# Attention step schedule: row-maximum work paced by size, with a cap on how far it runs ahead of the scores

A Trainium2 kernel in raw Bass, reviewed for correctness before it was run.

## The reference

~~~python
import numpy as np
import jax
import jax.numpy as jnp
def _softmax(x, axis=-1):
    return jax.nn.softmax(x, axis=axis)
def _gelu(x):
    return jax.nn.gelu(x, approximate=True)
def _silu(x):
    return jax.nn.silu(x)
def _sigmoid(x):
    return jax.nn.sigmoid(x)
def _layernorm(x, axis=-1, eps=1e-05):
    m = jnp.mean(x, axis=axis, keepdims=True)
    v = jnp.var(x, axis=axis, keepdims=True)
    return (x - m) / jnp.sqrt(v + eps)
def _scatter_add(tgt, idx, src, axis=0):
    return tgt.at[idx].add(src)
def _segment_sum(src, seg, n):
    return jax.ops.segment_sum(src, seg, n)
kernel_name = 'mk_early_fusion_d1_tok_img256_r4_47b9ef'
def setup_inputs(seed: int=0):
    np.random.seed(seed)
    _w = jnp.asarray
    def _rec_inputs():
        import jax
        import jax.numpy as jnp
        _rk = jax.random.key(seed)
        x = 7.22013e-05 + 1.00017 * jax.random.normal(jax.random.fold_in(_rk, 1), (2, 64, 64, 64), jnp.float32)
        txt = 0.00220843 + 2.0805 * jax.random.normal(jax.random.fold_in(_rk, 2), (2, 77, 64), jnp.float32)
        return (x, txt)
    x, txt = _rec_inputs()
    def _L0_tok_setup():
        import jax, jax.numpy as jnp
        import numpy as np
        K = 3
        PAD = (K - 1) // 2
        BN_EPS = 1e-05
        def _unfold(x):
            b, c, h, w = x.shape
            xp = jnp.pad(x, ((0, 0), (0, 0), (PAD, PAD), (PAD, PAD)))
            shifts = [xp[:, :, i:i + h, j:j + w] for i in range(K) for j in range(K)]
            return jnp.stack(shifts, axis=2)
        key = jax.random.key(seed)
        ks = jax.random.split(key, 4)
        b, c, h, w = (8, 64, 64, 64)
        cr = c // 4
        x = jax.random.normal(ks[0], (b, c, h, w), dtype=jnp.float32)
        conv1_w = jax.random.normal(ks[1], (cr, c), dtype=jnp.float32) * (1.0 / np.sqrt(c))
        conv1_b = jnp.zeros((cr,), dtype=jnp.float32)
        bn_gamma = jnp.ones((cr,), dtype=jnp.float32)
        bn_beta = jnp.zeros((cr,), dtype=jnp.float32)
        bn_mean = jnp.zeros((cr,), dtype=jnp.float32)
        bn_var = jnp.ones((cr,), dtype=jnp.float32)
        conv2_w = jax.random.normal(ks[2], (K * K, cr), dtype=jnp.float32) * (1.0 / np.sqrt(cr))
        conv2_b = jnp.zeros((K * K,), dtype=jnp.float32)
        return {'x': x, 'conv1_w': conv1_w, 'conv1_b': conv1_b, 'bn_gamma': bn_gamma, 'bn_beta': bn_beta, 'bn_mean': bn_mean, 'bn_var': bn_var, 'conv2_w': conv2_w, 'conv2_b': conv2_b}
    _L0_tok_all = _L0_tok_setup()
    _L0_tok_in = {k: v for k, v in _L0_tok_all.items() if k in ('conv1_w', 'conv1_b', 'bn_gamma', 'bn_beta', 'bn_mean', 'bn_var', 'conv2_w', 'conv2_b')}
    del _L0_tok_all
    def _L0_attn_setup():
        import jax, jax.numpy as jnp
        import numpy as np
        import math
        PI = math.pi
        def _encode_phase(x, w1, b1, w2, b2):
            h = jnp.tanh(jnp.einsum('bld,ed->ble', x, w1) + b1)
            return jnp.tanh(jnp.einsum('bld,kd->blk', h, w2) + b2) * PI
        key = jax.random.key(seed)
        ks = jax.random.split(key, 12)
        B, L, D, K = (2, 512, 64, 32)
        s = 0.02
        return {'x': jax.random.normal(ks[0], (B, L, D), dtype=jnp.float32), 'kw1': jax.random.normal(ks[1], (D, D), dtype=jnp.float32) * s, 'kb1': jnp.zeros((D,), dtype=jnp.float32), 'kw2': jax.random.normal(ks[2], (K, D), dtype=jnp.float32) * s, 'kb2': jnp.zeros((K,), dtype=jnp.float32), 'qw1': jax.random.normal(ks[3], (D, D), dtype=jnp.float32) * s, 'qb1': jnp.zeros((D,), dtype=jnp.float32), 'qw2': jax.random.normal(ks[4], (K, D), dtype=jnp.float32) * s, 'qb2': jnp.zeros((K,), dtype=jnp.float32), 'vw': jax.random.normal(ks[5], (D, D), dtype=jnp.float32) * s, 'vb': jnp.zeros((D,), dtype=jnp.float32)}
    _L0_attn_all = _L0_attn_setup()
    _L0_attn_in = {k: v for k, v in _L0_attn_all.items() if k in ('kw1', 'kb1', 'kw2', 'kb2', 'qw1', 'qb1', 'qw2', 'qb2', 'vw', 'vb')}
    del _L0_attn_all
    def _L0_ffn_setup():
        import jax, jax.numpy as jnp
        import numpy as np
        B, S, H, NH, NE = (4, 256, 64, 4, 4)
        D = H // NH
        EPS = 1e-08
        def layernorm(x, g, b):
            m = jnp.mean(x, axis=-1, keepdims=True)
            v = jnp.mean((x - m) ** 2, axis=-1, keepdims=True)
            return (x - m) / jnp.sqrt(v + EPS) * g + b
        key = jax.random.key(seed)
        ks = jax.random.split(key, 18)
        sc = 0.05
        return {'x': jax.random.normal(ks[0], (B, S, H), jnp.float32), 'hl_w': jax.random.normal(ks[1], (NH, D, H), jnp.float32) * sc, 'hl_b': jax.random.normal(ks[2], (NH, D), jnp.float32) * sc, 'wq': jax.random.normal(ks[3], (NH, NE, D, D), jnp.float32) * sc, 'wk': jax.random.normal(ks[4], (NH, D, D), jnp.float32) * sc, 'wv': jax.random.normal(ks[5], (NH, D, D), jnp.float32) * sc, 'gate_w': jax.random.normal(ks[6], (NH, NE, NE * D), jnp.float32) * sc, 'gate_b': jax.random.normal(ks[7], (NH, NE), jnp.float32) * sc, 'ln_g': jnp.ones((D,), jnp.float32), 'ln_b': jnp.zeros((D,), jnp.float32), 'fc1_w': jax.random.normal(ks[8], (D, D), jnp.float32) * sc, 'fc1_b': jax.random.normal(ks[9], (D,), jnp.float32) * sc, 'fc2_w': jax.random.normal(ks[10], (D, D), jnp.float32) * sc, 'fc2_b': jax.random.normal(ks[11], (D,), jnp.float32) * sc, 'fnorm_g': jnp.ones((D,), jnp.float32), 'fnorm_b': jnp.zeros((D,), jnp.float32), 'fgate_w': jax.random.normal(ks[12], (NH, H), jnp.float32) * sc}
    _L0_ffn_all = _L0_ffn_setup()
    _L0_ffn_in = {k: v for k, v in _L0_ffn_all.items() if k in ('hl_w', 'hl_b', 'wq', 'wk', 'wv', 'gate_w', 'gate_b', 'ln_g', 'ln_b', 'fc1_w', 'fc1_b', 'fc2_w', 'fc2_b', 'fnorm_g', 'fnorm_b', 'fgate_w')}
    del _L0_ffn_all
    return {'x': x, 'txt': txt, 'L0_tok_conv1_w': _L0_tok_in['conv1_w'], 'L0_tok_conv1_b': _L0_tok_in['conv1_b'], 'L0_tok_bn_gamma': _L0_tok_in['bn_gamma'], 'L0_tok_bn_beta': _L0_tok_in['bn_beta'], 'L0_tok_bn_mean': _L0_tok_in['bn_mean'], 'L0_tok_bn_var': _L0_tok_in['bn_var'], 'L0_tok_conv2_w': _L0_tok_in['conv2_w'], 'L0_tok_conv2_b': _L0_tok_in['conv2_b'], 'L0_attn_kw1': _L0_attn_in['kw1'], 'L0_attn_kb1': _L0_attn_in['kb1'], 'L0_attn_kw2': _L0_attn_in['kw2'], 'L0_attn_kb2': _L0_attn_in['kb2'], 'L0_attn_qw1': _L0_attn_in['qw1'], 'L0_attn_qb1': _L0_attn_in['qb1'], 'L0_attn_qw2': _L0_attn_in['qw2'], 'L0_attn_qb2': _L0_attn_in['qb2'], 'L0_attn_vw': _L0_attn_in['vw'], 'L0_attn_vb': _L0_attn_in['vb'], 'L0_ffn_hl_w': _L0_ffn_in['hl_w'], 'L0_ffn_hl_b': _L0_ffn_in['hl_b'], 'L0_ffn_wq': _L0_ffn_in['wq'], 'L0_ffn_wk': _L0_ffn_in['wk'], 'L0_ffn_wv': _L0_ffn_in['wv'], 'L0_ffn_gate_w': _L0_ffn_in['gate_w'], 'L0_ffn_gate_b': _L0_ffn_in['gate_b'], 'L0_ffn_ln_g': _L0_ffn_in['ln_g'], 'L0_ffn_ln_b': _L0_ffn_in['ln_b'], 'L0_ffn_fc1_w': _L0_ffn_in['fc1_w'], 'L0_ffn_fc1_b': _L0_ffn_in['fc1_b'], 'L0_ffn_fc2_w': _L0_ffn_in['fc2_w'], 'L0_ffn_fc2_b': _L0_ffn_in['fc2_b'], 'L0_ffn_fnorm_g': _L0_ffn_in['fnorm_g'], 'L0_ffn_fnorm_b': _L0_ffn_in['fnorm_b'], 'L0_ffn_fgate_w': _L0_ffn_in['fgate_w']}
def reference(x, txt, L0_tok_conv1_w, L0_tok_conv1_b, L0_tok_bn_gamma, L0_tok_bn_beta, L0_tok_bn_mean, L0_tok_bn_var, L0_tok_conv2_w, L0_tok_conv2_b, L0_attn_kw1, L0_attn_kb1, L0_attn_kw2, L0_attn_kb2, L0_attn_qw1, L0_attn_qb1, L0_attn_qw2, L0_attn_qb2, L0_attn_vw, L0_attn_vb, L0_ffn_hl_w, L0_ffn_hl_b, L0_ffn_wq, L0_ffn_wk, L0_ffn_wv, L0_ffn_gate_w, L0_ffn_gate_b, L0_ffn_ln_g, L0_ffn_ln_b, L0_ffn_fc1_w, L0_ffn_fc1_b, L0_ffn_fc2_w, L0_ffn_fc2_b, L0_ffn_fnorm_g, L0_ffn_fnorm_b, L0_ffn_fgate_w):
    import jax
    import jax.numpy as jnp
    def _L0_tok_ref(x, conv1_w, conv1_b, bn_gamma, bn_beta, bn_mean, bn_var, conv2_w, conv2_b):
        import jax, jax.numpy as jnp
        import numpy as np
        K = 3
        PAD = (K - 1) // 2
        BN_EPS = 1e-05
        def _unfold(x):
            b, c, h, w = x.shape
            xp = jnp.pad(x, ((0, 0), (0, 0), (PAD, PAD), (PAD, PAD)))
            shifts = [xp[:, :, i:i + h, j:j + w] for i in range(K) for j in range(K)]
            return jnp.stack(shifts, axis=2)
        b, c, h, w = x.shape
        y = jnp.einsum('oc,bchw->bohw', conv1_w, x) + conv1_b[None, :, None, None]
        y = (y - bn_mean[None, :, None, None]) * (bn_gamma[None, :, None, None] * jax.lax.rsqrt(bn_var + BN_EPS)[None, :, None, None]) + bn_beta[None, :, None, None]
        y = jax.nn.relu(y)
        wdyn = jnp.einsum('ok,bkhw->bohw', conv2_w, y) + conv2_b[None, :, None, None]
        patches = _unfold(x)
        out = jnp.einsum('bckhw,bkhw->bchw', patches, wdyn)
        return out.reshape(b, h * w, c)
    def _L0_attn_ref(x, kw1, kb1, kw2, kb2, qw1, qb1, qw2, qb2, vw, vb):
        import jax, jax.numpy as jnp
        import numpy as np
        import math
        PI = math.pi
        def _encode_phase(x, w1, b1, w2, b2):
            h = jnp.tanh(jnp.einsum('bld,ed->ble', x, w1) + b1)
            return jnp.tanh(jnp.einsum('bld,kd->blk', h, w2) + b2) * PI
        B, L, D = x.shape
        key_phase = _encode_phase(x, kw1, kb1, kw2, kb2)
        query_phase = _encode_phase(x, qw1, qb1, qw2, qb2)
        K = key_phase.shape[-1]
        value = jnp.einsum('bld,ed->ble', x, vw) + vb
        cos_k = jnp.cos(key_phase)[..., None]
        sin_k = jnp.sin(key_phase)[..., None]
        v_exp = value[:, :, None, :]
        mem_real = jnp.cumsum(cos_k * v_exp, axis=1)
        mem_imag = jnp.cumsum(sin_k * v_exp, axis=1)
        cos_q = jnp.cos(query_phase)[..., None]
        sin_q = jnp.sin(query_phase)[..., None]
        retrieved = jnp.sum(mem_real * cos_q + mem_imag * sin_q, axis=2)
        positions = jnp.arange(1, L + 1, dtype=x.dtype)
        norm = jnp.sqrt(positions * K)[None, :, None]
        return retrieved / norm
    def _L0_ffn_ref(x, hl_w, hl_b, wq, wk, wv, gate_w, gate_b, ln_g, ln_b, fc1_w, fc1_b, fc2_w, fc2_b, fnorm_g, fnorm_b, fgate_w):
        import jax, jax.numpy as jnp
        import numpy as np
        B, S, H, NH, NE = (4, 256, 64, 4, 4)
        D = H // NH
        EPS = 1e-08
        def layernorm(x, g, b):
            m = jnp.mean(x, axis=-1, keepdims=True)
            v = jnp.mean((x - m) ** 2, axis=-1, keepdims=True)
            return (x - m) / jnp.sqrt(v + EPS) * g + b
        b, s, h = x.shape
        nh, d, _ = wk.shape
        ne = wq.shape[1]
        sx = jnp.einsum('bsh,ndh->bnsd', x, hl_w) + hl_b[None, :, None, :]
        pad = sx == 0
        q = jnp.einsum('bnsd,neod->bneso', sx, wq)
        k = jnp.einsum('bnsd,nod->bnso', sx, wk)
        v = jnp.einsum('bnsd,nod->bnso', sx, wv)
        causal = jnp.where(jnp.tril(jnp.ones((s, s), bool)), 0.0, -jnp.inf).astype(x.dtype)
        scores = jnp.einsum('bnesd,bntd->bnest', q, k) * d ** 0.5 + causal
        att = jax.nn.softmax(scores, axis=-1)
        qkv = jnp.einsum('bnest,bntd->bnesd', att, v)
        qkv = jnp.where(pad[:, :, None], 0.0, qkv)
        out = jnp.transpose(qkv, (0, 1, 3, 2, 4)).reshape(b, nh, s, ne * d)
        gs = jax.nn.softmax(jnp.einsum('bnsf,nef->bnse', out, gate_w) + gate_b[None, :, None, :], axis=-1)
        mixed = jnp.einsum('bnsed,bnse->bnsd', out.reshape(b, nh, s, ne, d), gs)
        resid = sx[jnp.arange(nh), jnp.arange(nh)]
        hn = layernorm(mixed + resid, ln_g, ln_b)
        f_n = jnp.transpose(hn, (0, 2, 1, 3)).reshape(b, s, h)
        fx = f_n.reshape(b, s, nh, d)
        pm = fx == 0
        hx = jnp.where(pm, 0.0, fx @ fc1_w.T + fc1_b)
        hx = jax.nn.relu(hx)
        hx = jnp.where(pm, 0.0, hx @ fc2_w.T + fc2_b)
        hx = layernorm(hx + fx, fnorm_g, fnorm_b)
        fout = hx.reshape(b, s, h)
        fg = jax.nn.softmax(fout @ fgate_w.T, axis=-1)
        return (fout.reshape(b, s, nh, d) * fg[..., None]).reshape(b, s, h)
    h = _L0_tok_ref(x, L0_tok_conv1_w, L0_tok_conv1_b, L0_tok_bn_gamma, L0_tok_bn_beta, L0_tok_bn_mean, L0_tok_bn_var, L0_tok_conv2_w, L0_tok_conv2_b)
    h = jnp.concatenate([h, txt], axis=1)
    h = h + _L0_attn_ref(_layernorm(h, axis=-1), L0_attn_kw1, L0_attn_kb1, L0_attn_kw2, L0_attn_kb2, L0_attn_qw1, L0_attn_qb1, L0_attn_qw2, L0_attn_qb2, L0_attn_vw, L0_attn_vb)
    h = h + _L0_ffn_ref(_layernorm(h, axis=-1), L0_ffn_hl_w, L0_ffn_hl_b, L0_ffn_wq, L0_ffn_wk, L0_ffn_wv, L0_ffn_gate_w, L0_ffn_gate_b, L0_ffn_ln_g, L0_ffn_ln_b, L0_ffn_fc1_w, L0_ffn_fc1_b, L0_ffn_fc2_w, L0_ffn_fc2_b, L0_ffn_fnorm_g, L0_ffn_fnorm_b, L0_ffn_fgate_w)
    return h
_drawn_inputs = setup_inputs
def setup_inputs(seed=0):
    import zlib
    import numpy as np
    out = dict(_drawn_inputs(seed))
    spreads = {'L0_tok_conv1_b': (0.0, 0.8),
     'L0_tok_bn_gamma': (1.0, 0.6),
     'L0_tok_bn_beta': (0.0, 0.528),
     'L0_tok_bn_mean': (0.0, 0.8),
     'L0_tok_bn_var': (1.0, 0.6),
     'L0_tok_conv2_b': (0.0, 0.8),
     'L0_attn_kb1': (0.0, 0.8),
     'L0_attn_kb2': (0.0, 0.1),
     'L0_attn_qb1': (0.0, 0.8),
     'L0_attn_qb2': (0.0, 0.1),
     'L0_attn_vb': (0.0, 0.1),
     'L0_ffn_ln_g': (1.0, 0.6),
     'L0_ffn_ln_b': (0.0, 0.8),
     'L0_ffn_fnorm_g': (1.0, 0.6),
     'L0_ffn_fnorm_b': (0.0, 0.8)}
    factors = {'txt': 5.023,
     'L0_attn_kw1': 8.0,
     'L0_attn_kw2': 8.0,
     'L0_attn_qw1': 8.0,
     'L0_attn_qw2': 8.0,
     'L0_ffn_hl_w': 4.727,
     'L0_ffn_hl_b': 8.0,
     'L0_ffn_wq': 8.0,
     'L0_ffn_wk': 8.0,
     'L0_ffn_wv': 8.0,
     'L0_ffn_gate_w': 8.0,
     'L0_ffn_gate_b': 8.0,
     'L0_ffn_fc1_w': 8.0,
     'L0_ffn_fc1_b': 8.0,
     'L0_ffn_fc2_w': 8.0,
     'L0_ffn_fc2_b': 8.0,
     'L0_ffn_fgate_w': 8.0}
    for name, (base, spread) in spreads.items():
        noise = np.random.default_rng([zlib.crc32(name.encode()), seed]).standard_normal(out[name].shape)
        drawn = base * np.exp(spread * noise) if base else spread * noise
        out[name] = jnp.asarray(drawn.astype(out[name].dtype))
    for name, factor in factors.items():
        out[name] = (out[name] * factor).astype(out[name].dtype)
    return out
~~~

## The kernel before

This version passed the check below.

Parts that the change does not touch are left out, as marked.

~~~python
import numpy as np
import concourse.bass as bass
from concourse import mybir
from contextlib import ExitStack
BATCH, CH, ROWS, COLS, TEXT = 2, 64, 64, 64, 77
FEAT = 64
IMAGE = CH * ROWS
TOKENS = IMAGE + TEXT
P = 128
TILES = -(-TOKENS // P)
PADDED = TILES * P
TAPS = 9
REDUCED = 16
PHASES = 32
NH, NE, HD = 4, 4, 16
HEADS = BATCH * NH
TURNS = HEADS
BN_EPS, LN_EPS, FFN_EPS = 1e-5, 1e-5, 1e-8
BANK = 512
CHUNKS = [(c, min(BANK, PADDED - c)) for c in range(0, PADDED, BANK)]
NEG = -3.0e38
PI_BELOW = 3.1415925
WIDTHS = [
# ... lines 24 to 34 left out
PACKED = _n
def build(nc, x, txt, packed, out):
    fp32, bf16 = mybir.dt.float32, mybir.dt.bfloat16
    ALU, ACT, AX = mybir.AluOpType, mybir.ActivationFunctionType, mybir.AxisListType
    top = ExitStack()
    def sem(name):
        return top.enter_context(nc.semaphore(name))
    tokens_dram = nc.dram_tensor("tokens_scratch", [BATCH, IMAGE, FEAT], fp32, kind="Internal").ap()
    keys_dram = nc.dram_tensor("keys_scratch", [3, P + HD, PADDED], bf16, kind="Internal").ap()
    queries_dram = nc.dram_tensor("queries_scratch", [3, P + HD, NE, PADDED], bf16, kind="Internal").ap()
    with top:
        def sb(stack, name, shape, dt=fp32):
            return stack.enter_context(nc.sbuf_tensor(name, shape, dt))
        def pb(stack, name, shape, dt=fp32):
            return stack.enter_context(nc.psum_tensor(name, shape, dt))
        con = sb(top, "con", [P, PACKED])
        hid = sb(top, "hid", [P, TILES, BATCH * FEAT])
        def const(name, p0=0, p1=P, c0=0, c1=None):
            a, b = AT[name]
            return con[p0:p1, a + c0:(b if c1 is None else a + c1)]
        class Chain:
            def __init__(self, name):
                self.sem, self.n = sem(name), 0
            def __call__(self, eng, ins):
                self.n += 1
                ins.then_inc(self.sem, 1)
                eng.wait_ge(self.sem, self.n)
        def normalise_vector(dve, chain, data, cent, work, stat, groups, width, eps, squares, centred, varred, rooted):
            def wide(s):
                return s.unsqueeze(2).to_broadcast([P, groups, width])
            chain(dve, nc.vector.tensor_reduce(stat[:, 0, 0:groups], data, AX.X, ALU.add))
            chain(dve, nc.vector.tensor_scalar(stat[:, 0, 0:groups], stat[:, 0, 0:groups], 1.0 / width, None, ALU.mult))
            chain(dve, nc.vector.tensor_tensor(cent, data, wide(stat[:, 0, 0:groups]), ALU.subtract))
            nc.vector.tensor_scalar(stat[:, 3, 0:1], stat[:, 0, 0:1], 0.0, None, ALU.mult).then_inc(centred, 1)
            dve.wait_ge(squares, 1)
            chain(dve, nc.vector.tensor_reduce(stat[:, 1, 0:groups], work, AX.X, ALU.add))
            nc.vector.tensor_scalar(stat[:, 1, 0:groups], stat[:, 1, 0:groups], 1.0 / width, eps, ALU.mult, ALU.add)\
                .then_inc(varred, 1)
            dve.wait_ge(rooted, 1)
            chain(dve, nc.vector.reciprocal(stat[:, 2, 0:groups], stat[:, 2, 0:groups]))
            chain(dve, nc.vector.tensor_tensor(cent, cent, wide(stat[:, 2, 0:groups]), ALU.mult))
        def normalise_scalar(act, cent, work, stat, groups, squares, centred, varred, rooted):
            act.wait_ge(centred, 1)
            nc.scalar.activation(work, cent, ACT.Square).then_inc(squares, 1)
            act.wait_ge(varred, 1)
            nc.scalar.activation(stat[:, 2, 0:groups], stat[:, 1, 0:groups], ACT.Sqrt).then_inc(rooted, 1)
        with ExitStack() as st:
# ... lines 82 to 94 left out
            NPX = ROWS * COLS // BANK
            R = BANK // COLS
            QR = BATCH * REDUCED
            with nc.Block() as block:
# ... lines 99 to 169 left out
                def _(pool):
                    nc.gpsimd.memset(hid[:, TILES - 1, :], 0.0).then_inc(hid_zero, 1)
                    for q in range(NPX):
                        a = acc[:, q * BANK:(q + 1) * BANK]
                        for k in range(TAPS):
                            n = q * TAPS + k
                            pool.wait_ge(tap_prod, n + 1)
                            if k == 0:
                                ins = nc.gpsimd.tensor_copy(a, prod[:, n % 4, :])
                            else:
                                pool.wait_ge(tap_added, n)
                                ins = nc.gpsimd.tensor_tensor(a, a, prod[:, n % 4, :], ALU.add)
                            ins.then_inc(tap_added, 1)
        HALF = BATCH * FEAT
        GROUPS = TILES * BATCH
        with ExitStack() as st:
            stat = sb(st, "stat", [P, 4, GROUPS])
            cent = sb(st, "cent", [P, TILES, HALF])
            work = sb(st, "work", [P, TILES, HALF])
            normT = sb(st, "normT", [P, PADDED])
            hkq = sb(st, "hkq", [P, 2, 2, BANK])
            feat = [sb(st, f"feat{k}", [P, PADDED]) for k in range(2)]
            fold_abs = [cent[:, :, :].rearrange("p i f -> p (i f)"), work[:, :, :].rearrange("p i f -> p (i f)")]
            ps = [pb(st, f"ps2_{k}", [P, BANK]) for k in range(8)]
            names = ("squares", "centred", "varred", "rooted")
# ... lines 195 to 199 left out
            with nc.Block() as block:
                v3 = lambda a: a[:, :, :].rearrange("p i (b f) -> p (i b) f", b=BATCH)
                @block.vector
                def _(dve):
                    normalise_vector(dve, own, v3(hid), v3(cent), v3(work), stat, GROUPS, FEAT, LN_EPS, *ln1)
                    nc.vector.tensor_scalar(stat[:, 3, 0:1], stat[:, 0, 0:1], 0.0, None, ALU.mult).then_inc(ln1_done, 1)
                    for k in range(2):
                        dve.wait_ge(l2_done, 2 * len(CHUNKS))
                        nc.vector.scalar_tensor_tensor(fold_abs[k], feat[k][:, :], const("phase", 0, P, 0, 1), feat[k][:, :],
                                                       ALU.mult, ALU.max).then_inc(abs_done, 1)
                @block.tensor
                def _(pe):
                    pe.wait_ge(ln1_done, 1)
                    for c, (c0, w) in enumerate(CHUNKS):
# ... lines 214 to 217 left out
                        last.then_inc(tr_mm, 1)
                    for c in range(len(CHUNKS) + 1):
                        if c < len(CHUNKS):
                            c0, w = CHUNKS[c]
                            pe.wait_ge(tr_done, c + 1)
# ... lines 223 to 238 left out
                def _(act):
                    normalise_scalar(act, v3(cent), v3(work), stat, GROUPS, *ln1)
                    for c, (c0, w) in enumerate(CHUNKS):
                        act.wait_ge(tr_mm, c + 1)
                        nc.scalar.activation(normT[:, c0:c0 + w], ps[c % 2][:, 0:w], ACT.Copy).then_inc(tr_done, 1)
                    for c in range(len(CHUNKS) + 1):
                        if c < len(CHUNKS):
                            c0, w = CHUNKS[c]
                            for k, name in enumerate(("kb1", "qb1")):
# ... lines 248 to 271 left out
            with nc.Block() as block:
                @block.tensor
                def _(pe):
                    for i in range(TILES + 1):
# ... lines 276 to 287 left out
                        if i >= 1:
                            j = i - 1
                            t = slice(j * P, (j + 1) * P)
                            if j == 0:
                                pe.wait_ge(st_zero, 2)
                            else:
                                pe.wait_ge(m_sb, BATCH * j)
                            if j >= 2:
# ... lines 296 to 316 left out
                def _(dve):
                    for k in range(2):
                        nc.vector.memset(state[:, k, :], 0.0).then_inc(st_zero, 1)
                    for i in range(TILES + 1):
# ... lines 321 to 330 left out
                        if i >= 1:
# ... lines 332 to 335 left out
                            if j < TILES - 1:
                                dve.wait_ge(m_mm, j + 1)
                                dve.wait_ge(m_sb, BATCH * j) if j else dve.wait_ge(st_zero, 2)
                                for b in range(BATCH):
                                    f = slice(b * FEAT, (b + 1) * FEAT)
# ... lines 341 to 345 left out
        with ExitStack() as st:
            stat = sb(st, "stat3", [P, 4, GROUPS])
            cent = sb(st, "cent3", [P, TILES, HALF])
            work = sb(st, "work3", [P, TILES, HALF])
            normT = work[:, :, :].rearrange("p i f -> p (i f)")
            sxT = cent[:, :, :].rearrange("p i f -> p (i f)")
            part = sb(st, "part", [P, 2, 3, PADDED], bf16)
# ... lines 353 to 360 left out
            NC = len(CHUNKS)
            MATS = 1 + NE
            vals = values[:, :, :].rearrange("p h (i f) -> p h i f", f=32)
            with nc.Block() as block:
                @block.vector
                def _(dve):
                    normalise_vector(dve, own, v3(hid), v3(cent), v3(work), stat, GROUPS, FEAT, LN_EPS, *ln2)
                    nc.vector.tensor_scalar(stat[:, 3, 0:1], stat[:, 0, 0:1], 0.0, None, ALU.mult).then_inc(ln2_done, 1)
                    dve.wait_ge(val_one, HEADS)
# ... lines 370 to 380 left out
                    for m in range(MATS):
                        for c, (c0, w) in enumerate(CHUNKS):
                            n = m * NC + c
                            dve.wait_ge(part1, n + 1)
                            if n >= 3:
                                dve.wait_ge(part3, n - 2)
                            nc.vector.scalar_tensor_tensor(rest[:, n % 3, 0:w], ps[4 + n % 4][:, 0:w], 1.0 if m == 0 else float(HD) ** 0.5,
                                                           part[:, m % 2, 0, c0:c0 + w], ALU.mult, ALU.subtract).then_inc(rest1, 1)
                @block.tensor
                def _(pe):
# ... lines 391 to 414 left out
                    for m in range(MATS):
                        wt = const("wk") if m == 0 else const("wq", 0, P, (m - 1) * P, m * P)
                        for c, (c0, w) in enumerate(CHUNKS):
                            n = m * NC + c
# ... lines 419 to 422 left out
                def _(act):
                    normalise_scalar(act, v3(cent), v3(work), stat, GROUPS, *ln2)
                    act.wait_ge(ln2_done, 1)
                    for c, (c0, w) in enumerate(CHUNKS):
# ... lines 427 to 430 left out
                        act.wait_ge(sx_mm, c + 1)
                        nc.scalar.activation(sxT[:, c0:c0 + w], ps[2 + c % 2][:, 0:w], ACT.Identity, bias=const("hl_b")).then_inc(sx_done, 1)
                    for m in range(MATS):
                        if m >= 2:
                            act.wait_ge(part_out, 32 * (m - 1))
                        for c in range(NC + 1):
                            if c < NC:
                                c0, w = CHUNKS[c]
                                n = m * NC + c
                                act.wait_ge(proj_mm, n + 1)
                                nc.scalar.activation(part[:, m % 2, 0, c0:c0 + w], ps[4 + n % 4][:, 0:w], ACT.Copy,
                                                     scale=1.0 if m == 0 else float(HD) ** 0.5).then_inc(part1, 1)
                            if c >= 1:
                                c0, w = CHUNKS[c - 1]
                                n = m * NC + c - 1
                                act.wait_ge(rest1, n + 1)
                                nc.scalar.activation(part[:, m % 2, 1, c0:c0 + w], rest[:, n % 3, 0:w], ACT.Copy).then_inc(part2, 1)
                @block.gpsimd
                def _(pool):
                    nc.gpsimd.memset(values[:, :, :], 0.0).then_inc(val_zero, 1)
                    pool.wait_ge(val_zero, 1)
                    for h in range(HEADS):
                        nc.gpsimd.memset(vals[:, h, :, HD:HD + 1], 1.0).then_inc(val_one, 1)
                    for m in range(MATS):
                        if m >= 2:
                            pool.wait_ge(part_out, 32 * (m - 1))
                        for c, (c0, w) in enumerate(CHUNKS):
                            n = m * NC + c
                            pool.wait_ge(part2, n + 1)
                            nc.gpsimd.tensor_tensor(part[:, m % 2, 2, c0:c0 + w], rest[:, n % 3, 0:w], part[:, m % 2, 1, c0:c0 + w],
                                                    ALU.subtract).then_inc(part3, 1)
                @block.sync
                def _(sp):
                    for m in range(MATS):
                        sp.wait_ge(part3, (m + 1) * NC)
                        dst = keys_dram if m == 0 else queries_dram[:, :, m - 1, :]
                        sp.dma_start(dst[:, 0:P, :].rearrange("a p t -> p a t"), part[:, m % 2, :, :]).then_inc(part_out, 16)
                        sp.dma_start(dst[:, P:P + HD, :].rearrange("a p t -> p a t"), part[0:HD, m % 2, :, :]).then_inc(part_out, 16)
                        sp.wait_ge(part_out, 32 * (m + 1))
        attn = sb(mid, "attn", [P, TILES, HEADS, NE * HD])
        K6 = 6 * HD
        KM = K6 + 3 * NE
        QSLOTS = 3
        QGROUPS = -(-TILES // 4)
        assert QGROUPS % QSLOTS == 0
        RING = 3
        with ExitStack() as st:
            keys = sb(st, "keys", [P, PADDED], bf16)
            query = sb(st, "query", [P, QSLOTS, NE, BANK], bf16)
            vhead = sb(st, "vhead", [P, TILES * 32])
            NP = 8
            prob = sb(st, "prob", [P, NP, BANK])
            osum = sb(st, "osum", [P, BANK])
            identb = sb(st, "identb", [P, P], bf16)
            negs = sb(st, "negs", [P, P], bf16)
            negt = sb(st, "negt", [P, NE, P], bf16)
            pmax = sb(st, "pmax", [P, 2, NE, 8])
            nmax = sb(st, "nmax", [P, 2, NE])
            mrest = sb(st, "mrest", [P, NE])
            mpart = sb(st, "mpart", [P, 2, NE * 32], bf16)
            rden = sb(st, "rden", [P, NE])
            ps_max = [pb(st, f"ps_max{k}", [P, 2 * BANK]) for k in range(2)]
            ps_ring = [pb(st, f"ps_ring{k}", [P, BANK]) for k in range(RING)]
            ps_av = pb(st, "ps_av", [P, BANK])
            prep, head_go, head_done, heads_clear = sem("prep"), sem("head_go"), sem("head_done"), sem("heads_clear")
            k_in = [sem(f"k_in{k}") for k in range(3)]
            q_in = [sem(f"q_in{k}") for k in range(QSLOTS)]
            turns = sem("turns")
            (v_in, qk_mm, exp_done, av_mm, av_read, fold_mm, divided, max_mm, max_read, row_max, split_a, split_b, split_c, max_split,
             bias_mm, bias_in, rec_done) = loop_sems = [sem(n) for n in (
                "v_in", "qk_mm", "exp_done", "av_mm", "av_read", "fold_mm", "divided", "max_mm", "max_read", "row_max", "split_a",
                "split_b", "split_c", "max_split", "bias_mm", "bias_in", "rec_done")]
            def max_items(i):
                length = (i + 1) * P
                full, tail = length // (2 * BANK), length % (2 * BANK)
                items = [[(e, u * 2 * BANK, 2 * BANK)] for u in range(full) for e in range(NE)]
                if tail > BANK:
                    items += [[(e, full * 2 * BANK, tail)] for e in range(NE)]
                elif tail:
                    items += [[(e, full * 2 * BANK, tail), (e + 1, full * 2 * BANK, tail)] for e in range(0, NE, 2)]
                return items, full + (tail > 0)
            LAG_AV, LAG_READ, LAG_FOLD, LAG_BIAS = 3, 4, 8, 6
            blocks = [(i, j) for i in range(TILES) for j in range(i + 1)]
            first = {i: i * (i + 1) // 2 for i in range(TILES + 1)}
            steps = []
            max_at = []
            for i in range(TILES):
                max_at.append(len(max_items(i)[0]))
            def max_row_steps(i, lo, hi):
                for k in range(lo, hi):
                    steps.append(("max", i, k))
                if hi == max_at[i] and lo < hi:
                    steps.append(("rowmax", i, 0))
            pending = {}
            def at_slot(k, step):
                pending.setdefault(k, []).append(step)
            for i in range(TILES):
                at_slot(first[i] if i == 0 else min(first[i - 1] + LAG_BIAS, first[i]), ("bias", i, 0))
                end = first[i + 1] - 1
                for g in range(0, i + 1, 4):
                    at_slot(min(first[i] + g + 3, end) + LAG_AV, ("av", i, g))
                at_slot(end + LAG_READ, ("read", i, 0))
                next_end = first[min(i + 2, TILES)] - 1 if i + 1 < TILES else end + LAG_FOLD
                at_slot(min(end + LAG_FOLD, next_end + LAG_READ), ("fold", i, 0))
            for i in range(2):
                max_row_steps(i, 0, max_at[i])
            total = len(blocks)
            order = {"fold": 0, "read": 1, "av": 2, "bias": 3}
            for k in range(total + LAG_FOLD + 1):
                for s in sorted(pending.get(k, []), key=lambda s: (order[s[0]], s[1], s[2])):
                    steps.append(s)
                if k < total:
                    i, j = blocks[k]
                    steps.append(("score", i, j))
                    if i + 2 < TILES:
                        n = max_at[i + 2]
                        max_row_steps(i + 2, j * n // (i + 1), (j + 1) * n // (i + 1))
            uses = [s for s in steps if s[0] in ("score", "bias", "fold")]
            bank_of = {s: n % RING for n, s in enumerate(uses)}
            use_before = {s: (uses[n - RING] if n >= RING else None) for n, s in enumerate(uses)}
            KPIECES = [(0, 16 * P), (16 * P, 32 * P), (32 * P, PADDED)]
            nblock = {b: n for n, b in enumerate(blocks)}
            nmaxes = {(i, k): sum(max_at[:i]) + k for i in range(TILES) for k in range(max_at[i])}
            av_groups = {}
            for s in steps:
                if s[0] == "av":
                    av_groups[(s[1], s[2])] = len(av_groups)
            group_of = {(i, j): av_groups[(i, j // 4 * 4)] for i, j in blocks}
            with nc.Block() as block:
                @block.sync
                def _(sp):
                    def load_keys(head_row, piece):
                        c0, c1 = KPIECES[piece]
                        for k in range(3):
                            r0 = (0, 3 * HD, 5 * HD)[k]
                            sp.dma_start(keys[r0:r0 + (3 - k) * HD, c0:c1],
                                         keys_dram[0:3 - k, bass.ds(head_row, HD), c0:c1]).then_inc(k_in[piece], 16)
                    def load_queries(head_row, g):
                        w = min(BANK, PADDED - g * BANK)
                        for k in range(3):
                            r0 = (0, 3 * HD, 5 * HD)[k]
                            for c in range(3 - k):
                                sp.dma_start(query[r0 + c * HD:r0 + (c + 1) * HD, g % QSLOTS, :, 0:w],
                                             queries_dram[k, bass.ds(head_row, HD), :, g * BANK:g * BANK + w])\
                                    .then_inc(q_in[g % QSLOTS], 16)
                    load_keys(0, 0)
                    load_queries(0, 0)
                    load_queries(0, 1)
                    load_keys(0, 1)
                    load_keys(0, 2)
                    with sp.Fori(0, TURNS) as h:
                        for g in range(2, QGROUPS + 2):
                            if g >= QSLOTS:
                                sp.wait_ge(qk_mm, first[4 * (g - QSLOTS + 1)])
                            if g < QGROUPS:
                                load_queries(h * HD, g)
                            else:
                                load_queries(h * HD + HD, g - QGROUPS)
                        for piece in range(3):
                            sp.wait_ge(qk_mm, first[TILES - 1] + KPIECES[piece][1] // P)
                            load_keys(h * HD + HD, piece)
                        sp.wait_ge(head_done, 4 * h + 4)
                        sp.sem_inc(turns, 1)
                        for s in loop_sems:
                            sp.sem_clear(s)
                        sp.sem_inc(heads_clear, 1)
                    for piece in range(3):
                        sp.wait_ge(k_in[piece], 48 * (TURNS + 1))
                    for g in range(2):
                        sp.wait_ge(q_in[g], 96 * (TURNS * QGROUPS // QSLOTS + 1))
                @block.gpsimd
                def _(pool):
                    nc.gpsimd.memset(keys[K6:P, :], 1.0).then_inc(prep, 1)
                    pool.wait_ge(prep, 1)
                    nc.gpsimd.memset(mpart[:, :, :], 0.0).then_inc(prep, 1)
                    nc.gpsimd.tensor_copy(identb[:, :], const("ident")).then_inc(prep, 1)
                    nc.gpsimd.tensor_copy(negs[:, :], const("neg_s")).then_inc(prep, 1)
                    for e in range(NE):
                        nc.gpsimd.tensor_copy(negt[:, e, :], const("neg_t")).then_inc(prep, 1)
                    pool.wait_ge(prep, 4 + NE)
                    with pool.Fori(0, TURNS) as h:
                        for c0, c1 in ((0, 4 * 32), (4 * 32, TILES * 32)):
                            nc.gpsimd.tensor_copy(vhead[:, c0:c1].unsqueeze(1), values[:, bass.ds(h, 1), c0:c1]).then_inc(v_in, 1)
                        for i in range(TILES):
                            diag = [mpart[:, i % 2, 4 * a:].rearrange("p c -> p c")[:, 0:3 * 33 + 1:33] for a in range(3)]
                            pool.wait_ge(row_max, i + 1)
                            if i >= 2:
                                pool.wait_ge(bias_mm, i - 1)
                            nc.gpsimd.tensor_copy(diag[0], nmax[:, i % 2, :]).then_inc(split_a, 1)
                            pool.wait_ge(split_a, i + 1)
                            nc.gpsimd.tensor_tensor(mrest[:, :], nmax[:, i % 2, :], diag[0], ALU.subtract).then_inc(split_b, 1)
                            pool.wait_ge(split_b, i + 1)
                            nc.gpsimd.tensor_copy(diag[1], mrest[:, :]).then_inc(split_c, 1)
                            pool.wait_ge(split_c, i + 1)
                            nc.gpsimd.tensor_tensor(diag[2], mrest[:, :], diag[1], ALU.subtract).then_inc(max_split, 1)
                        pool.wait_ge(max_split, TILES)
                        pool.sem_inc(head_done, 1)
                        pool.wait_ge(heads_clear, h + 1)
                @block.scalar
                def _(act):
                    with act.Fori(0, TURNS) as h:
                        for kind, i, j in steps:
                            if kind == "score":
                                n = nblock[(i, j)]
# ... lines 635 to 642 left out
                            elif kind == "read":
                                act.wait_ge(av_mm, av_groups[(i, i // 4 * 4)] + 1)
                                if i >= 1:
                                    act.wait_ge(fold_mm, i)
                                k = min(P, 32 * (i + 1))
                                nc.scalar.activation(osum[0:k, :], ps_av[0:k, :], ACT.Copy).then_inc(av_read, 1)
                        act.wait_ge(av_read, TILES)
# ... lines 650 to 654 left out
                def _(dve):
                    with dve.Fori(0, TURNS) as h:
                        for kind, i, j in steps:
                            if kind == "max":
                                n = nmaxes[(i, j)]
                                items, parts = max_items(i)
                                pieces = items[j]
                                e0, key0, w = pieces[0]
                                dve.wait_ge(max_mm, n + 1)
                                src = ps_max[n % 2][:, 0:w] if len(pieces) == 1 else \
                                    ps_max[n % 2][:, :].rearrange("p (a c) -> p a c", a=2)[:, :, 0:w]
                                u = key0 // (2 * BANK)
                                if len(pieces) == 1:
                                    dst = pmax[:, i % 2, e0, u:u + 1]
                                else:
                                    dst = pmax[:, i % 2, e0:e0 + 2, u]
                                nc.vector.tensor_reduce(dst, src, AX.X, ALU.max).then_inc(max_read, 1)
                            elif kind == "rowmax":
                                parts = max_items(i)[1]
                                dve.wait_ge(max_read, nmaxes[(i, max_at[i] - 1)] + 1)
                                if i >= 2:
                                    dve.wait_ge(max_split, i - 1)
                                nc.vector.tensor_reduce(nmax[:, i % 2, :], pmax[:, i % 2, :, 0:parts], AX.X, ALU.max, negate=True)\
                                    .then_inc(row_max, 1)
                            elif kind == "fold":
# ... lines 680 to 691 left out
                def _(pe):
                    pe.wait_ge(prep, 4 + NE)
                    with pe.Fori(0, TURNS) as h:
                        loaded = -1
                        for step in steps:
                            kind, i, j = step
                            slot, s = i // 4 % QSLOTS, slice(i % 4 * P, (i % 4 + 1) * P)
                            if kind in ("score", "bias", "fold"):
                                bank = ps_ring[bank_of[step]]
                                before = use_before[step]
                                if before:
                                    if before[0] == "score":
                                        pe.wait_ge(exp_done, nblock[before[1:]] + 1)
                                    else:
                                        pe.wait_ge(bias_in if before[0] == "bias" else divided, before[1] + 1)
                            if kind == "max":
                                n = nmaxes[(i, j)]
                                if i // 4 > loaded:
                                    loaded = i // 4
                                    pe.wait_ge(q_in[slot], 96 * (QGROUPS // QSLOTS) * h + 96 * (loaded // QSLOTS + 1))
                                if j == 0 and i * P in [c0 for c0, _ in KPIECES]:
                                    pe.wait_ge(k_in[[c0 for c0, _ in KPIECES].index(i * P)], 48 * h + 48)
                                if n >= 2:
                                    pe.wait_ge(max_read, n - 1)
                                for a, (e, key0, w) in enumerate(max_items(i)[0][j]):
                                    for c in range(0, w, BANK):
                                        cw = min(BANK, w - c)
                                        diag = key0 + c + cw == (i + 1) * P
                                        o = ps_max[n % 2][:, a * BANK + c:a * BANK + c + cw]
# ... lines 721 to 740 left out
                            elif kind == "av":
                                hi = min(j + 3, i)
                                pe.wait_ge(exp_done, nblock[(i, hi)] + 1)
                                if j == 0 and i >= 1:
                                    pe.wait_ge(av_read, i)
                                if (i, j) in ((0, 0), (4, 4)):
                                    pe.wait_ge(v_in, 1 + (i > 0))
                                for jj in range(j, hi + 1):
                                    q = jj % 4
                                    last = nc.tensor.matmul(ps_av[32 * q:32 * q + 32, :], vhead[:, jj * 32:(jj + 1) * 32],
                                                            prob[:, nblock[(i, jj)] % NP, :], start=(jj < 4), stop=(jj + 4 > i))
                                last.then_inc(av_mm, 1)
                            elif kind == "fold":
                                pe.wait_ge(av_read, i + 1)
                                k = min(P, 32 * (i + 1))
                                for e in range(NE):
                                    last = nc.tensor.matmul(bank[:, e * 32:(e + 1) * 32], osum[0:k, e * P:(e + 1) * P],
# ... lines 758 to 762 left out
        with ExitStack() as st:
# ... lines 764 to 774 left out
            G = TILES * HEADS
# ... lines 776 to 785 left out
            cent = scratch[:, 0:PADDED].rearrange("p (g d) -> p g d", d=HD)
            work = scratch[:, PADDED:2 * PADDED].rearrange("p (g d) -> p g d", d=HD)
            NTP = (TILES + 15) // 16
            def broad(row):
                return row.unsqueeze(1).to_broadcast([P, G, HD])
            with nc.Block() as block:
                @block.vector
                def _(dve):
# ... lines 794 to 800 left out
                    for k in range(NTP):
                        nt = min(16, TILES - 16 * k)
                        own(dve, nc.vector.tensor_tensor(
                            gate[:, 16 * k:16 * k + nt, :], ps[2 + k][:, 0:32 * nt].rearrange("p (i c) -> p i c", c=32),
                            const("gate_b").unsqueeze(1).to_broadcast([P, nt, 32]), ALU.add))
                    gate4 = gate[:, :, :].rearrange("p i (g e) -> p (i g) e", e=NE)
                    own(dve, nc.vector.tensor_reduce(gsum[:, 0, :], gate4, AX.X, ALU.max))
                    nc.vector.tensor_tensor(gate4, gate4, gsum[:, 0, :].unsqueeze(2).to_broadcast([P, G, NE]), ALU.subtract).then_inc(g_sub, 1)
                    dve.wait_ge(g_exp, 1)
# ... lines 810 to 819 left out
                    for b in range(BATCH):
                        for n0, n1 in ((0, 1), (1, NH)):
                            m = mix[:, :, (b * NH + n0) * HD:(b * NH + n1) * HD]
                            src = min(n0, BATCH - 1) * NH
                            own(dve, nc.vector.tensor_tensor(m, m, sx_tok[:, :, (src + n0) * HD:(src + n1) * HD], ALU.add))
                    normalise_vector(dve, own, g16(mix), cent, work, stat, G, HD, FFN_EPS, *ln3)
                    own(dve, nc.vector.tensor_tensor(cent, cent, broad(const("ln_g")), ALU.mult))
                    nc.vector.tensor_tensor(g16(mix), cent, broad(const("ln_b")), ALU.add).then_inc(fn_done, 1)
# ... lines 828 to 832 left out
                    for c, (c0, w) in enumerate(CHUNKS):
# ... lines 834 to 836 left out
                        nc.vector.tensor_tensor(cc, ps[c % 2][:, 0:w].rearrange("p (i f) -> p i f", f=P),
                                                const("fc2_b").unsqueeze(1).to_broadcast([P, nt, P]), ALU.add).then_inc(f2_read, 1)
                    dve.wait_ge(f2_read, len(CHUNKS))
                    own(dve, nc.vector.scalar_tensor_tensor(cent, g16(mix), 0.0, cent, ALU.not_equal, ALU.mult))
                    own(dve, nc.vector.tensor_tensor(g16(mix), cent, g16(mix), ALU.add))
                    normalise_vector(dve, own, g16(mix), cent, work, stat, G, HD, FFN_EPS, *ln4)
                    own(dve, nc.vector.tensor_tensor(cent, cent, broad(const("fn_g")), ALU.mult))
                    nc.vector.tensor_tensor(g16(mix), cent, broad(const("fn_b")), ALU.add).then_inc(fout_done, 1)
                    dve.wait_ge(fg_mm, TILES)
                    lg = ps[2][:, 0:G].rearrange("p (g n) -> p g n", n=NH)
                    own(dve, nc.vector.tensor_reduce(stat[:, 0, 0:GROUPS], lg, AX.X, ALU.max))
                    fgv = gsum[:, 0, :].rearrange("p (g n) -> p g n", n=NH)
                    nc.vector.tensor_tensor(fgv, lg, stat[:, 0, 0:GROUPS].unsqueeze(2).to_broadcast([P, GROUPS, NH]), ALU.subtract)\
# ... lines 850 to 906 left out
                def _(act):
# ... lines 908 to 913 left out
                    nc.scalar.activation(flat(gate), flat(gate), ACT.Exp).then_inc(g_exp, 1)
                    normalise_scalar(act, cent, work, stat, G, *ln3)
                    for c, (c0, w) in enumerate(CHUNKS):
                        act.wait_ge(ft_mm, c + 1)
                        nc.scalar.activation(fT[:, c0:c0 + w], ps[c % 2][:, 0:w], ACT.Copy).then_inc(ft_sb, 1)
                    for c, (c0, w) in enumerate(CHUNKS):
                        act.wait_ge(f1_mm, c + 1)
                        nc.scalar.activation(hT[:, c0:c0 + w], ps[2 + c % 2][:, 0:w], ACT.Relu, bias=const("fc1_b")).then_inc(f1_relu, 1)
                    normalise_scalar(act, cent, work, stat, G, *ln4)
                    for c, (c0, w) in enumerate(CHUNKS):
                        act.wait_ge(fo_mm, c + 1)
# ... lines 925 to 935 left out
def pack_constants(w):
# ... lines 937 to 945 left out
    def column(name, vector, copies):
        put(name, np.tile(vector, copies)[:, None])
# ... lines 948 to 952 left out
    for k, name in enumerate(("conv1_b", "bn_gamma", "bn_beta", "bn_mean", "bn_var")):
        put("bn", np.tile(w["L0_tok_" + name], BATCH)[:, None], 0, k)
# ... lines 955 to 961 left out
    row("vb", np.tile(w["L0_attn_vb"], BATCH))
# ... lines 963 to 974 left out
    row("gate_b", np.tile(w["L0_ffn_gate_b"].reshape(-1), BATCH))
# ... lines 976 to 980 left out
    row("fc2_b", np.tile(w["L0_ffn_fc2_b"], HEADS))
# ... lines 982 to 993 left out
    put("phase", np.stack([np.where(cosine, -1.0, 1.0), np.where(cosine, -PI_BELOW, PI_BELOW),
                           np.where(cosine, np.pi / 2, 0.0)], axis=1).astype(np.float32))
    return c
def kernel(**inputs):
    import concourse.bacc as _bacc
# ... lines 999 to 1002 left out
    args = [nc.dram_tensor(n, a.shape, mybir.dt.from_np(a.dtype), kind="ExternalInput").ap() for n, a in arrays.items()]
    out = nc.dram_tensor("out_dram", (BATCH, TOKENS, FEAT), mybir.dt.float32, kind="ExternalOutput").ap()
    build(nc, *args, out)
    r = _run(nc, [arrays], core_ids=[0])
    return r.results[0]["out_dram"]
~~~

## The change

The row-maximum pieces go into one queue, each weighed by its width in units of a 512-column bank, instead of being dealt out by count over the score blocks of the row two earlier. After each score block the schedule issues maximum pieces until their accumulated work meets a goal, so the load on the tensor and vector engines stays even. `LEAD = 44` caps that goal at that many units ahead of the scores. A closing condition at the end of each row makes sure that the next row's maxima have been issued.

~~~diff
--- before.py
+++ after.py
@@ -512,16 +512,17 @@
             LAG_AV, LAG_READ, LAG_FOLD, LAG_BIAS = 3, 4, 8, 6
             blocks = [(i, j) for i in range(TILES) for j in range(i + 1)]
             first = {i: i * (i + 1) // 2 for i in range(TILES + 1)}
             steps = []
-            max_at = []
-            for i in range(TILES):
-                max_at.append(len(max_items(i)[0]))
-            def max_row_steps(i, lo, hi):
-                for k in range(lo, hi):
-                    steps.append(("max", i, k))
-                if hi == max_at[i] and lo < hi:
+            max_at = [len(max_items(i)[0]) for i in range(TILES)]
+            max_queue = [(i, k, sum(w for _, _, w in max_items(i)[0][k]) / BANK) for i in range(TILES) for k in range(max_at[i])]
+            LEAD = 44
+            def next_max():
+                i, k, work = max_queue.pop(0)
+                steps.append(("max", i, k))
+                if k == max_at[i] - 1:
                     steps.append(("rowmax", i, 0))
+                return work
             pending = {}
             def at_slot(k, step):
                 pending.setdefault(k, []).append(step)
             for i in range(TILES):
@@ -531,21 +532,23 @@
                     at_slot(min(first[i] + g + 3, end) + LAG_AV, ("av", i, g))
                 at_slot(end + LAG_READ, ("read", i, 0))
                 next_end = first[min(i + 2, TILES)] - 1 if i + 1 < TILES else end + LAG_FOLD
                 at_slot(min(end + LAG_FOLD, next_end + LAG_READ), ("fold", i, 0))
-            for i in range(2):
-                max_row_steps(i, 0, max_at[i])
+            ahead = 0.0
+            while max_queue[0][0] < 2:
+                ahead += next_max()
             total = len(blocks)
             order = {"fold": 0, "read": 1, "av": 2, "bias": 3}
             for k in range(total + LAG_FOLD + 1):
                 for s in sorted(pending.get(k, []), key=lambda s: (order[s[0]], s[1], s[2])):
                     steps.append(s)
                 if k < total:
                     i, j = blocks[k]
                     steps.append(("score", i, j))
-                    if i + 2 < TILES:
-                        n = max_at[i + 2]
-                        max_row_steps(i + 2, j * n // (i + 1), (j + 1) * n // (i + 1))
+                    goal = first[min(i + 2, TILES)] + (j + 1) * (min(i + 3, TILES) if i + 2 < TILES else 0) / (i + 1)
+                    goal = min(goal, k + 1 + LEAD)
+                    while max_queue and (ahead + 1 <= goal or (j == i and max_queue[0][0] <= i + 1)):
+                        ahead += next_max()
             uses = [s for s in steps if s[0] in ("score", "bias", "fold")]
             bank_of = {s: n % RING for n, s in enumerate(uses)}
             use_before = {s: (uses[n - RING] if n >= RING else None) for n, s in enumerate(uses)}
             KPIECES = [(0, 16 * P), (16 * P, 32 * P), (32 * P, PADDED)]
~~~

## The check

The check is the build for the chip, then a run in the instruction-level simulator with its race detector on. The run must end, and the outputs must be finite and agree with the reference within bounds. The ways it can end:

A. it passes
B. a data race: two accesses to the same memory (SBUF, PSUM or DRAM) that nothing orders, a PSUM bank conflict among them
C. a semaphore race: a wait that different increments can meet, or an increment or clear that is not ordered with a wait and can change what the wait sees
D. deadlock or hang: instructions wait on each other for ever, whether the build finds the cycle, the simulator stops, or the run times out
E. NaN or inf turns up in an output or on the way
F. wrong values: finite, but they differ from the reference by more than the check allows
G. a read of memory that was never written or still holds another tile's data, or an access out of bounds
H. the build refuses the kernel: no space, an operand or instruction that the hardware rules do not allow, or a check of the builder such as low-precision accumulation
I. the chip stops the program with an error

## The review, before the run

The change alters only the order of `steps`. PE, DVE and ACT all walk that list, so the risk is a consumer placed ahead of its producer in PE's stream.

**Producer chain of a bias.** For row r:
- PE issues every `("max", r, k)`.
- DVE reduces each one, then runs `rowmax`, which increments `row_max`.
- Pool waits with `pool.wait_ge(row_max, i + 1)`, splits into `mpart[:, i % 2]` and increments `max_split`.
- PE's `("bias", r)` consumes `mpart`.

The bias body is among the omitted lines. `max_split` is the only visible signal that `mpart` is complete, and the old version passed the race detector, so PE must wait for `max_split >= r + 1` there. Every max piece of row r must therefore precede `("bias", r)` in `steps`.

**Where the bias sits.** The slot is unchanged: `min(first[i - 1] + LAG_BIAS, first[i])` with `LAG_BIAS = 6`. Pending steps are appended before that slot's score. The old code finished row r's maxima within score row r-2, so this always held.

**Where the maxima now sit.** The work of row r is exactly r+1 units, so row r is complete at `ahead = first[r+1]`. The uncapped goal leads the scores by about 2i+3 units, so the cap begins to bind near i = 21. From there `goal = k + 1 + 44`.

The last chance before `("bias", i+1)` is k = first[i]+5, where the goal is first[i]+50. Row i+1 needs first[i]+2i+3.

- **i = 23, bias 24 at slot 282.** At k = 281 the goal is 326. Row 24 ends at 325, and its last half-unit piece starts at 324.5. It fits.
- **i = 24, bias 25 at slot 306.** At k = 305 the goal is min(357.48, 350) = 350. Row 25 has length 3328, so it has twelve pieces of 2 units (325 to 349) and two paired pieces of 1. From 349 one piece is issued, giving 350. Then `ahead + 1 <= goal` reads 351 <= 350 and the loop stops. The final piece and `("rowmax", 25, 0)` come only after score (24, 6), behind the bias.
- **i = 31.** The row needs 65 units and the cap allows about 50, so later rows are worse.

The rescue clause `(j == i and max_queue[0][0] <= i + 1)` fires only at the end of score row i. The bias for row i+1 is at first[i]+6, far earlier in a long row.

PE would then stand at bias 25 waiting for split 26. Pool waits for `row_max` 26, DVE waits for the last `max_mm` of row 25, and PE has not issued that matmul. ACT runs out of scores and `sync` waits on `qk_mm`. This happens in the first trip of `Fori(0, TURNS)`.

**Checked and found safe:**
- Early rows: row 2 finishes at k = 0 and row 8 at the first block of score row 7, each before its bias.
- The relative order of `max` and `rowmax` is unchanged, so `pmax`, `nmax` and `ps_max` reuse keeps its `max_read` and `max_split` guards.
- `nmaxes` numbers pieces row by row, and the queue pops in the same order, so `max_mm` and `max_read` counts match.
- `bank_of` and `use_before` use only score, bias and fold steps, whose order is unchanged. The ring assignment is therefore the same.
- Query slots: maxima run no more than about one piece further ahead than before. A load of group g still needs only the scores of group g-3.
- The queue empties: at (31, 31) the clause admits row 32. Counts per trip are unchanged, so the `loop_sems` clears still match.
- Arithmetic, shapes, dtypes and tiles are untouched.

The place that deserves the least trust is the pairing of `goal = min(goal, k + 1 + LEAD)` with the unchanged bias slot.

Chances: A 4%, B 1%, C 1%, D 91%, E 0.5%, F 1%, G 0.5%, H 0.5%, I 0.5%.

Forecast: D

## The result

The version deadlocked.

~~~text
DeadlockException: Deadlock detected!
simulate(): machine quiescent with 25 timeline(s) still parked — deadlock:
  core 0 I-10782: parked on SemWait { wait: SyncWait { sync_type: semaphore, id: 175, ant_name: Some("qk_mm"), wait_mode: sem_ge_imm, wait_value: Some(406), wait_reg: None }, receive_overhead_ns: 0 }
  core 0 I-3429: parked on SemWait { wait: SyncWait { sync_type: semaphore, id: 183, ant_name: Some("row_max"), wait_mode: sem_ge_imm, wait_value: Some(26), wait_reg: None }, receive_overhead_ns: 8 }
  core 0 I-4546: parked on SemWait { wait: SyncWait { sync_type: semaphore, id: 188, ant_name: Some("bias_mm"), wait_mode: sem_ge_imm, wait_value: Some(26), wait_reg: None }, receive_overhead_ns: 8 }
  core 0 I-4548: parked on DeviceAcquire { device: Engine { engine: Activation, component: WAIT_STAGE }, role: OTHER, parts: DeviceParts { mask: 65535, mode: 0 } }
  core 0 I-6063: parked on SemWait { wait: SyncWait { sync_type: semaphore, id: 181, ant_name: Some("max_mm"), wait_mode: sem_ge_imm, wait_value: Some(196), wait_reg: None }, receive_overhead_ns: 7 }
  core 0 I-6065: parked on DeviceAcquire { device: Engine { engine: DVE, component: WAIT_STAGE }, role: OTHER, parts: DeviceParts { mask: 65535, mode: 0 } }
  core 0 I-8493: parked on DeviceAcquire { device: Engine { engine: PE, component: WAIT_STAGE }, role: OTHER, parts: DeviceParts { mask: 65535, mode: 0 } }
  core 0 I-8493: parked on SemWait { wait: SyncWait { sync_type: semaphore, id: 187, ant_name: Some("max_split"), wait_mode: sem_ge_imm, wait_value: Some(26), wait_reg: None }, receive_overhead_ns: 29 }
  core 0 I-8494: parked on DeviceAcquire { device: Engine { engine: PE, component: WAIT_STAGE }, role: OTHER, parts: DeviceParts { mask: 65535, mode: 0 } }
  core 0 I-8495: parked on DeviceAcquire { device: Engine { engine: PE, component: WAIT_STAGE }, role: OTHER, parts: DeviceParts { mask: 65535, mode: 0 } }
  core 0 I-8496: parked on DeviceAcquire { device: Engine { engine: PE, component: WAIT_STAGE }, role: OTHER, parts: DeviceParts { mask: 65535, mode: 0 } }
  core 0 I-8498: parked on DeviceAcquire { device: Engine { engine: PE, component: WAIT_STAGE }, role: OTHER, parts: DeviceParts { mask: 65535, mode: 0 } }
  core 0 I-8500: parked on DeviceAcquire { device: Engine { engine: PE, component: WAIT_STAGE }, role: OTHER, parts: DeviceParts { mask: 65535, mode: 0 } }
  core 0 I-8501: parked on DeviceAcquire { device: Engine { engine: PE, component: WAIT_STAGE }, role: OTHER, parts: DeviceParts { mask: 65535, mode: 0 } }
[cut]
~~~

## The repair

A later version passed the same check. Against the failing version:

~~~diff
--- before.py
+++ after.py
@@ -510,43 +510,50 @@
                     items += [[(e, full * 2 * BANK, tail), (e + 1, full * 2 * BANK, tail)] for e in range(0, NE, 2)]
                 return items, full + (tail > 0)
             LAG_AV, LAG_READ, LAG_FOLD, LAG_BIAS = 3, 4, 8, 6
             blocks = [(i, j) for i in range(TILES) for j in range(i + 1)]
             first = {i: i * (i + 1) // 2 for i in range(TILES + 1)}
             steps = []
             max_at = [len(max_items(i)[0]) for i in range(TILES)]
             max_queue = [(i, k, sum(w for _, _, w in max_items(i)[0][k]) / BANK) for i in range(TILES) for k in range(max_at[i])]
             LEAD = 44
+            row_ready = {}
+            k_now = 0
+            biased = 0
             def next_max():
                 i, k, work = max_queue.pop(0)
                 steps.append(("max", i, k))
                 if k == max_at[i] - 1:
                     steps.append(("rowmax", i, 0))
+                    row_ready[i] = k_now
                 return work
             pending = {}
             def at_slot(k, step):
                 pending.setdefault(k, []).append(step)
             for i in range(TILES):
-                at_slot(first[i] if i == 0 else min(first[i - 1] + LAG_BIAS, first[i]), ("bias", i, 0))
                 end = first[i + 1] - 1
                 for g in range(0, i + 1, 4):
                     at_slot(min(first[i] + g + 3, end) + LAG_AV, ("av", i, g))
                 at_slot(end + LAG_READ, ("read", i, 0))
                 next_end = first[min(i + 2, TILES)] - 1 if i + 1 < TILES else end + LAG_FOLD
                 at_slot(min(end + LAG_FOLD, next_end + LAG_READ), ("fold", i, 0))
             ahead = 0.0
             while max_queue[0][0] < 2:
                 ahead += next_max()
             total = len(blocks)
-            order = {"fold": 0, "read": 1, "av": 2, "bias": 3}
+            order = {"fold": 0, "read": 1, "av": 2}
             for k in range(total + LAG_FOLD + 1):
                 for s in sorted(pending.get(k, []), key=lambda s: (order[s[0]], s[1], s[2])):
                     steps.append(s)
+                k_now = k
+                while biased < TILES and (k == first[biased] or k >= row_ready.get(biased, k) + LAG_BIAS):
+                    steps.append(("bias", biased, 0))
+                    biased += 1
                 if k < total:
                     i, j = blocks[k]
                     steps.append(("score", i, j))
                     goal = first[min(i + 2, TILES)] + (j + 1) * (min(i + 3, TILES) if i + 2 < TILES else 0) / (i + 1)
                     goal = min(goal, k + 1 + LEAD)
                     while max_queue and (ahead + 1 <= goal or (j == i and max_queue[0][0] <= i + 1)):
                         ahead += next_max()
             uses = [s for s in steps if s[0] in ("score", "bias", "fold")]
             bank_of = {s: n % RING for n, s in enumerate(uses)}
~~~

## Which parts matter

Each of these was run through the same check:

- only the part of the repair at lines 519 to 519 (from `def next_max():`) of the failing version: deadlocked, as before
- only the part of the repair at lines 529 to 529 (from `at_slot(first[i] if i == 0 else min(first[i - 1] + LAG_BIAS, first[i])`) of the failing version: deadlocked, as before
- the repair without its part at lines 524 to 524 (from `return work`) of the failing version: passed the check
- the repair without its part at lines 540 to 540 (from `order = {"fold": 0, "read": 1, "av": 2, "bias": 3}`) of the failing version: passed the check
- the repair without its part at lines 544 to 544 (from `if k < total:`) of the failing version: deadlocked, as before

## Why

**The fault.** The change moved the maxima but left the bias slot as it was: `at_slot(first[i] if i == 0 else min(first[i - 1] + LAG_BIAS, first[i]), ("bias", i, 0))`. That slot assumed that row i's maxima and `rowmax` were already in `steps`. The old schedule ensured it, because it finished row i within score row i-2. The new one does not, because `goal = min(goal, k + 1 + LEAD)` holds the maxima back.

**Arithmetic for row 25.**
- The row is 3328 keys long, giving twelve pieces of 2 units and two of 1. Its work runs from `ahead` = 325 to 351.
- Its bias slot is `min(first[24] + 6, first[25])` = 306.
- The last chance before that slot is k = 305, where the goal is min(357.48, 350) = 350.
- The queue reaches 349, then 350. The test `ahead + 1 <= goal` is then 351 <= 350, so the loop stops.
- At k = 306 the bias is appended before score (24, 6), and `("max", 25, 13)` and `("rowmax", 25, 0)` come only after that score. The row is one unit late.

The clause `j == i and max_queue[0][0] <= i + 1` acts only at the end of score row 24, which is too late for a bias at its seventh block.

**The cycle, in code order.** PE reaches bias 25 before the last maximum of row 25 and parks on `max_split` 26. Pool at i = 25 waits for `row_max` 26. DVE must reduce the last piece before it reaches `rowmax` 25. Rows 0 to 24 hold 182 pieces and row 25 holds 14, so that piece has n = 195 and waits for `max_mm` 196. The matmul that raises it stands behind the parked bias in PE's stream. All three values match the message.

The other two waits follow. `qk_mm` 406 is first[28], which `sync` waits for at g = 9; PE has issued only 306 scores. `bias_mm` 26 cannot be Pool's wait, since Pool asks for `i - 1` and is stopped at i = 25. It is most likely ACT at its own bias step, whose lines are left out.

**The repair.** Two parts act together. One removes the `at_slot` line for the bias. The other places biases in the loop, at `k == first[biased]` or `LAG_BIAS` blocks after the row's `rowmax` was appended. By slot first[i] the end-of-row clause has issued row i's maxima, so a bias can no longer precede its producer. This cures the order; no wait was removed.

The runs agree:
- Without the placing loop before `if k < total:` the kernel still deadlocks. `steps` then holds no bias at all.
- The `at_slot` removal alone also deadlocks, for the same visible reason: Pool's `pool.wait_ge(bias_mm, i - 1)` has nothing to raise it. The message of those runs is not shown.
- The initialisations before `def next_max():` do nothing alone; they only define names that the loop and `next_max` use.
- Without `row_ready[i] = k_now` the check passes. The second test is then never true, and every bias falls at first[i]. That line only makes biases earlier.
- The edit to `order` is tidying; the check passes without it.

**A larger `LEAD` would not be enough (not run).** For i = 31 the uncapped goal is first[33] = 561. Row 32 ends with two half-unit pieces; at 560.5 the test is 561.5 <= 561. The last piece waits for block (31, 31), while the old slot puts bias 32 at 502.

**Not settled.** The message does not name the loop trip. `steps` is the same on every trip, so the first already meets the cycle.

## On a chip

A chip would hang too. Each engine runs its own stream and meets the others only through semaphores, and the Trainium skill page "Debugging Trainium Hangs" lists an unsatisfiable set of semaphore waits as a cause of kernel hangs. The page "TensorE: Matmul & The Clock Gate" says matmuls stay in program order, so PE could not bring the later maximum forward; no chip run is shown.

## The review in hindsight

The review was right, and the step that decided it was testing the unchanged bias slot against the new goal with numbers: "From 349 one piece is issued, giving 350. Then `ahead + 1 <= goal` reads 351 <= 350 and the loop stops." It cleared row 24 by the same test, and it named row 25 and the waits on split 26 and `row_max` 26; the tool printed both waits. It inferred PE's wait on `max_split` from the fact that no other visible signal shows `mpart` complete; the tool confirmed it.

One detail is loose: "ACT runs out of scores". The parked `bias_mm` 26 suggests that ACT stopped at its own bias step, since ACT walks the same `steps` list. This does not change the forecast.

## What to carry to other kernels

When a change re-paces producers in a static step list that several engines walk, find every consumer whose slot is still a fixed formula and check that the producer's last piece comes before it in every row. Test the largest rows, where a cap on run-ahead binds; here rows up to 24 fitted and row 25 was late by one unit. A catch-up clause helps only if it fires before the consumer's slot. Placing the consumer from the point where the producer is guaranteed to have been issued, as the repair does, makes this order independent of the pacing numbers.
